# Rebalancing the butterfly folding, the first context split and the PE table loads between GpSimd, VectorE and TensorE around the expert sweep

A Trainium2 kernel in raw Bass, reviewed for correctness before it was run.

## The reference

~~~python
import numpy as np
import jax
import jax.numpy as jnp
def _softmax(x, axis=-1):
    return jax.nn.softmax(x, axis=axis)
def _gelu(x):
    return jax.nn.gelu(x, approximate=True)
def _silu(x):
    return jax.nn.silu(x)
def _sigmoid(x):
    return jax.nn.sigmoid(x)
def _layernorm(x, axis=-1, eps=1e-05):
    m = jnp.mean(x, axis=axis, keepdims=True)
    v = jnp.var(x, axis=axis, keepdims=True)
    return (x - m) / jnp.sqrt(v + eps)
def _scatter_add(tgt, idx, src, axis=0):
    return tgt.at[idx].add(src)
def _segment_sum(src, seg, n):
    return jax.ops.segment_sum(src, seg, n)
kernel_name = 'mk_flamingo_gated_d2_seqx_r4_202a75'
def setup_inputs(seed: int=0):
    np.random.seed(seed)
    _w = jnp.asarray
    def _rec_inputs():
        import jax
        import jax.numpy as jnp
        _rk = jax.random.key(seed)
        x = 7.22e-05 + 1 * jax.random.normal(jax.random.fold_in(_rk, 1), (4, 512, 256), jnp.float32)
        _lenS = 512 - jax.random.randint(jax.random.fold_in(_rk, 7), (4,), 0, max(1, 512 // 4) + 1, jnp.int32)
        _lenS2 = 512 - jax.random.randint(jax.random.fold_in(_rk, 8), (4,), 0, max(1, 512 // 4) + 1, jnp.int32)
        _ctx_1024P = jax.random.normal(jax.random.fold_in(_rk, 11), (4, 16, 256), jnp.float32)
        _ctx_1024c = jax.random.dirichlet(jax.random.fold_in(_rk, 511), 0.3 * jnp.ones((16,), jnp.float32), (4, 512))
        _ctx_1024t = jnp.einsum('bsk,bkd->bsd', _ctx_1024c, _ctx_1024P)
        _ctx_1024t = _ctx_1024t * jax.lax.rsqrt(jnp.mean(jnp.square(_ctx_1024t)) + 1e-12) * 0.953939
        ctx_1024 = 4.13588e-05 + 0.999923 * (_ctx_1024t + 0.3 * jax.random.normal(jax.random.fold_in(_rk, 611), (4, 512, 256), jnp.float32))
        _g = jax.random.normal(jax.random.fold_in(_rk, 9001), (2, 2), jnp.float32)
        _g = jnp.sign(_g) * jnp.maximum(jnp.abs(_g), 1.0) + (_g == 0) * 1.0
        g_xattn = _g[0]
        g_ffn = _g[1]
        return (x, ctx_1024, g_xattn, g_ffn)
    x, ctx_1024, g_xattn, g_ffn = _rec_inputs()
    def _L0_xattn_setup():
        import jax, jax.numpy as jnp
        import numpy as np
        D_EMB = 256
        N_HEADS = 16
        D_K = D_EMB // N_HEADS
        B, L = (4, 512)
        key = jax.random.key(seed)
        kx, kc, kq, kk, kv, ko = jax.random.split(key, 6)
        bound = float(np.sqrt(3.0 / D_EMB))
        uni = lambda k: jax.random.uniform(k, (D_EMB, D_EMB), jnp.float32, -bound, bound)
        return {'x': jax.random.normal(kx, (B, L, D_EMB), jnp.float32), 'context': jax.random.normal(kc, (B, L, D_EMB), jnp.float32), 'Wq': uni(kq), 'Wk': uni(kk), 'Wv': uni(kv), 'Wo': uni(ko)}
    _L0_xattn_all = _L0_xattn_setup()
    _L0_xattn_in = {k: v for k, v in _L0_xattn_all.items() if k in ('Wq', 'Wk', 'Wv', 'Wo')}
    del _L0_xattn_all
    def _L0_ffn_setup():
        import jax, jax.numpy as jnp
        import numpy as np
        HIDDEN = 256
        INTER = 1024
        N_EXPERTS = 8
        def geglu(x, w1, w2, w3):
            return jax.nn.gelu(x @ w1, approximate=False) * (x @ w2) @ w3
        key = jax.random.key(seed)
        ks = jax.random.split(key, 8)
        s = 0.02
        x = jax.random.normal(ks[0], (2, 512, HIDDEN), dtype=jnp.float32)
        w1s = jax.random.normal(ks[1], (HIDDEN, INTER), dtype=jnp.float32) * s
        w2s = jax.random.normal(ks[2], (HIDDEN, INTER), dtype=jnp.float32) * s
        w3s = jax.random.normal(ks[3], (INTER, HIDDEN), dtype=jnp.float32) * s
        W1 = jax.random.normal(ks[4], (N_EXPERTS, HIDDEN, INTER), dtype=jnp.float32) * s
        W2 = jax.random.normal(ks[5], (N_EXPERTS, HIDDEN, INTER), dtype=jnp.float32) * s
        W3 = jax.random.normal(ks[6], (N_EXPERTS, INTER, HIDDEN), dtype=jnp.float32) * s
        Wg = jax.random.normal(ks[7], (HIDDEN, N_EXPERTS), dtype=jnp.float32) * s
        return {'x': x, 'w1s': w1s, 'w2s': w2s, 'w3s': w3s, 'W1': W1, 'W2': W2, 'W3': W3, 'Wg': Wg}
    _L0_ffn_all = _L0_ffn_setup()
    _L0_ffn_in = {k: v for k, v in _L0_ffn_all.items() if k in ('w1s', 'w2s', 'w3s', 'W1', 'W2', 'W3', 'Wg')}
    del _L0_ffn_all
    def _L1_xattn_setup():
        import jax, jax.numpy as jnp
        import numpy as np
        D_MODEL = 256
        B, S = (4, 512)
        key = jax.random.key(seed)
        ks = jax.random.split(key, 10)
        s = 1.0 / np.sqrt(D_MODEL)
        return {'k': jax.random.normal(ks[0], (B, S, D_MODEL), jnp.float32), 'v': jax.random.normal(ks[1], (B, S, D_MODEL), jnp.float32), 'q': jax.random.normal(ks[2], (B, S, D_MODEL), jnp.float32), 'Wk': jax.random.normal(ks[3], (D_MODEL, D_MODEL), jnp.float32) * s, 'Wv': jax.random.normal(ks[4], (D_MODEL, D_MODEL), jnp.float32) * s, 'bv': jnp.zeros((D_MODEL,), jnp.float32), 'Wq': jax.random.normal(ks[5], (D_MODEL, D_MODEL), jnp.float32) * s, 'bq': jnp.zeros((D_MODEL,), jnp.float32), 'Wo': jax.random.normal(ks[6], (D_MODEL, D_MODEL), jnp.float32) * s, 'bo': jnp.zeros((D_MODEL,), jnp.float32)}
    _L1_xattn_all = _L1_xattn_setup()
    _L1_xattn_in = {k: v for k, v in _L1_xattn_all.items() if k in ('Wk', 'Wv', 'bv', 'Wq', 'bq', 'Wo', 'bo')}
    del _L1_xattn_all
    def _L1_ffn_setup():
        import jax, jax.numpy as jnp
        import numpy as np
        D_MODEL = 256
        EXPANSION = 4
        D_HIDDEN = D_MODEL * EXPANSION
        NUM_STAGES = int(np.log2(D_HIDDEN))
        def butterfly(y, weights, dim):
            lead = y.shape[:-1]
            for stage in range(weights.shape[0]):
                s = 2 ** stage
                nb = dim // (2 * s)
                yr = y.reshape(*lead, nb, 2, s)
                a = yr[..., 0, :]
                b = yr[..., 1, :]
                w = weights[stage].reshape(nb, s, 2, 2)
                na = w[..., 0, 0] * a + w[..., 0, 1] * b
                nb2 = w[..., 1, 0] * a + w[..., 1, 1] * b
                y = jnp.stack([na, nb2], axis=-2).reshape(*lead, dim)
            return y
        key = jax.random.key(seed)
        ks = jax.random.split(key, 6)
        B, S = (4, 512)
        x = jax.random.normal(ks[0], (B, S, D_MODEL), jnp.float32)
        W_exp = jax.random.normal(ks[1], (D_MODEL, D_HIDDEN), jnp.float32) * 0.02
        b_exp = jnp.zeros((D_HIDDEN,), jnp.float32)
        up_weights = jax.random.normal(ks[2], (NUM_STAGES, D_HIDDEN // 2, 2, 2), jnp.float32) * 0.02
        up_bias = jnp.zeros((D_HIDDEN,), jnp.float32)
        down_weights = jax.random.normal(ks[3], (NUM_STAGES, D_HIDDEN // 2, 2, 2), jnp.float32) * 0.02
        W_con = jax.random.normal(ks[4], (D_HIDDEN, D_MODEL), jnp.float32) * 0.02
        b_con = jnp.zeros((D_MODEL,), jnp.float32)
        down_bias = jnp.zeros((D_MODEL,), jnp.float32)
        return dict(x=x, W_exp=W_exp, b_exp=b_exp, up_weights=up_weights, up_bias=up_bias, down_weights=down_weights, W_con=W_con, b_con=b_con, down_bias=down_bias)
    _L1_ffn_all = _L1_ffn_setup()
    _L1_ffn_in = {k: v for k, v in _L1_ffn_all.items() if k in ('W_exp', 'b_exp', 'up_weights', 'up_bias', 'down_weights', 'W_con', 'b_con', 'down_bias')}
    del _L1_ffn_all
    return {'x': x, 'ctx_1024': ctx_1024, 'g_xattn': g_xattn, 'g_ffn': g_ffn, 'L0_xattn_Wq': _L0_xattn_in['Wq'], 'L0_xattn_Wk': _L0_xattn_in['Wk'], 'L0_xattn_Wv': _L0_xattn_in['Wv'], 'L0_xattn_Wo': _L0_xattn_in['Wo'], 'L0_ffn_w1s': _L0_ffn_in['w1s'], 'L0_ffn_w2s': _L0_ffn_in['w2s'], 'L0_ffn_w3s': _L0_ffn_in['w3s'], 'L0_ffn_W1': _L0_ffn_in['W1'], 'L0_ffn_W2': _L0_ffn_in['W2'], 'L0_ffn_W3': _L0_ffn_in['W3'], 'L0_ffn_Wg': _L0_ffn_in['Wg'], 'L1_xattn_Wk': _L1_xattn_in['Wk'], 'L1_xattn_Wv': _L1_xattn_in['Wv'], 'L1_xattn_bv': _L1_xattn_in['bv'], 'L1_xattn_Wq': _L1_xattn_in['Wq'], 'L1_xattn_bq': _L1_xattn_in['bq'], 'L1_xattn_Wo': _L1_xattn_in['Wo'], 'L1_xattn_bo': _L1_xattn_in['bo'], 'L1_ffn_W_exp': _L1_ffn_in['W_exp'], 'L1_ffn_b_exp': _L1_ffn_in['b_exp'], 'L1_ffn_up_weights': _L1_ffn_in['up_weights'], 'L1_ffn_up_bias': _L1_ffn_in['up_bias'], 'L1_ffn_down_weights': _L1_ffn_in['down_weights'], 'L1_ffn_W_con': _L1_ffn_in['W_con'], 'L1_ffn_b_con': _L1_ffn_in['b_con'], 'L1_ffn_down_bias': _L1_ffn_in['down_bias']}
def reference(x, ctx_1024, g_xattn, g_ffn, L0_xattn_Wq, L0_xattn_Wk, L0_xattn_Wv, L0_xattn_Wo, L0_ffn_w1s, L0_ffn_w2s, L0_ffn_w3s, L0_ffn_W1, L0_ffn_W2, L0_ffn_W3, L0_ffn_Wg, L1_xattn_Wk, L1_xattn_Wv, L1_xattn_bv, L1_xattn_Wq, L1_xattn_bq, L1_xattn_Wo, L1_xattn_bo, L1_ffn_W_exp, L1_ffn_b_exp, L1_ffn_up_weights, L1_ffn_up_bias, L1_ffn_down_weights, L1_ffn_W_con, L1_ffn_b_con, L1_ffn_down_bias):
    import jax
    import jax.numpy as jnp
    def _L0_xattn_ref(x, context, Wq, Wk, Wv, Wo):
        import jax, jax.numpy as jnp
        import numpy as np
        D_EMB = 256
        N_HEADS = 16
        D_K = D_EMB // N_HEADS
        B, L = (4, 512)
        b, length, d = x.shape
        Q = (x @ Wq.T).reshape(b, length, N_HEADS, D_K).swapaxes(-2, -1)
        K = (context @ Wk.T).reshape(b, length, N_HEADS, D_K).swapaxes(-2, -1)
        V = (context @ Wv.T).reshape(b, length, N_HEADS, D_K).swapaxes(-2, -1)
        qk = jnp.einsum('blih,bljh->blij', Q, K) / jnp.sqrt(jnp.asarray(D_K, x.dtype))
        attn = jax.nn.softmax(qk, axis=-1)
        valued = jnp.einsum('blij,bljh->blih', attn, V)
        concat = valued.swapaxes(-2, -1).reshape(b, length, d)
        return concat @ Wo.T
    def _L0_ffn_ref(x, w1s, w2s, w3s, W1, W2, W3, Wg):
        import jax, jax.numpy as jnp
        import numpy as np
        HIDDEN = 256
        INTER = 1024
        N_EXPERTS = 8
        def geglu(x, w1, w2, w3):
            return jax.nn.gelu(x @ w1, approximate=False) * (x @ w2) @ w3
        B, T, C = x.shape
        xf = x.reshape(-1, C)
        shared = geglu(xf, w1s, w2s, w3s)
        logits = xf @ Wg
        idx = jnp.argmax(logits, axis=-1)
        final = jnp.zeros_like(xf)
        for e in range(N_EXPERTS):
            y = geglu(xf, W1[e], W2[e], W3[e])
            final = final + jnp.where((idx == e)[:, None], y, 0.0)
        return (shared + final).reshape(B, T, C)
    def _L1_xattn_ref(k, v, q, Wk, Wv, bv, Wq, bq, Wo, bo):
        import jax, jax.numpy as jnp
        import numpy as np
        D_MODEL = 256
        B, S = (4, 512)
        kp = jnp.einsum('bsd,ed->bse', k, Wk)
        vp = jnp.einsum('bsd,ed->bse', v, Wv) + bv
        qp = jnp.einsum('bsd,ed->bse', q, Wq) + bq
        scale = 1.0 / jnp.sqrt(jnp.float32(kp.shape[-1]))
        scores = jnp.einsum('bqd,bkd->bqk', qp, kp) * scale
        probs = jax.nn.softmax(scores, axis=-1)
        ctx = jnp.einsum('bqk,bkd->bqd', probs, vp)
        return jnp.einsum('bqd,ed->bqe', ctx, Wo) + bo
    def _L1_ffn_ref(x, W_exp, b_exp, up_weights, up_bias, down_weights, W_con, b_con, down_bias):
        import jax, jax.numpy as jnp
        import numpy as np
        D_MODEL = 256
        EXPANSION = 4
        D_HIDDEN = D_MODEL * EXPANSION
        NUM_STAGES = int(np.log2(D_HIDDEN))
        def butterfly(y, weights, dim):
            lead = y.shape[:-1]
            for stage in range(weights.shape[0]):
                s = 2 ** stage
                nb = dim // (2 * s)
                yr = y.reshape(*lead, nb, 2, s)
                a = yr[..., 0, :]
                b = yr[..., 1, :]
                w = weights[stage].reshape(nb, s, 2, 2)
                na = w[..., 0, 0] * a + w[..., 0, 1] * b
                nb2 = w[..., 1, 0] * a + w[..., 1, 1] * b
                y = jnp.stack([na, nb2], axis=-2).reshape(*lead, dim)
            return y
        h = jnp.einsum('bsd,dh->bsh', x, W_exp) + b_exp
        h = butterfly(h, up_weights, D_HIDDEN)
        h = jax.nn.gelu(h + up_bias, approximate=False)
        h = butterfly(h, down_weights, D_HIDDEN)
        y = jnp.einsum('bsh,hd->bsd', h, W_con) + b_con
        return y + down_bias
    x = x + jnp.tanh(g_xattn[0]) * _L0_xattn_ref(_layernorm(x, axis=-1), ctx_1024, L0_xattn_Wq, L0_xattn_Wk, L0_xattn_Wv, L0_xattn_Wo)
    x = x + jnp.tanh(g_ffn[0]) * _L0_ffn_ref(_layernorm(x, axis=-1), L0_ffn_w1s, L0_ffn_w2s, L0_ffn_w3s, L0_ffn_W1, L0_ffn_W2, L0_ffn_W3, L0_ffn_Wg)
    x = x + jnp.tanh(g_xattn[1]) * _L1_xattn_ref(ctx_1024, ctx_1024, _layernorm(x, axis=-1), L1_xattn_Wk, L1_xattn_Wv, L1_xattn_bv, L1_xattn_Wq, L1_xattn_bq, L1_xattn_Wo, L1_xattn_bo)
    x = x + jnp.tanh(g_ffn[1]) * _L1_ffn_ref(_layernorm(x, axis=-1), L1_ffn_W_exp, L1_ffn_b_exp, L1_ffn_up_weights, L1_ffn_up_bias, L1_ffn_down_weights, L1_ffn_W_con, L1_ffn_b_con, L1_ffn_down_bias)
    return x
_drawn_inputs = setup_inputs
def setup_inputs(seed=0):
    import zlib
    import numpy as np
    out = dict(_drawn_inputs(seed))
    spreads = {'g_ffn': (-1.0, 0.6),
     'L1_xattn_bv': (0.0, 0.1),
     'L1_xattn_bq': (0.0, 0.519),
     'L1_xattn_bo': (0.0, 0.1),
     'L1_ffn_b_exp': (0.0, 0.1),
     'L1_ffn_up_bias': (0.0, 0.1),
     'L1_ffn_b_con': (0.0, 0.1),
     'L1_ffn_down_bias': (0.0, 0.1)}
    factors = {}
    for name, (base, spread) in spreads.items():
        noise = np.random.default_rng([zlib.crc32(name.encode()), seed]).standard_normal(out[name].shape)
        drawn = base * np.exp(spread * noise) if base else spread * noise
        out[name] = jnp.asarray(drawn.astype(out[name].dtype))
    for name, factor in factors.items():
        out[name] = (out[name] * factor).astype(out[name].dtype)
    return out
~~~

## The kernel before

This version passed the check below.

Parts that the change does not touch are left out, as marked.

~~~python
from contextlib import ExitStack
import numpy as np
import concourse.bass as bass
from concourse import mybir
F32 = mybir.dt.float32
F32R = mybir.dt.float32r
I32 = mybir.dt.int32
U32 = mybir.dt.uint32
ALU = mybir.AluOpType
ACT = mybir.ActivationFunctionType
AX = mybir.AxisListType
P = 128
B, L, D = 4, 512, 256
T = B * L // P
TB = L // P
KD = D // P
NH = 16
DK = D // NH
F = 1024
KF = F // P
NE = 8
NT = T + NE - 1
SLOTS = 3
WS = 3 * KD * F
LOW, HIGH = 7, 3
EPS = 1e-5
# ... lines 27 to 30 left out
def build(nc, x, ctxT, gates, wq0, wkv0, wo0, wg, wexp, wk1, wv1, wq1, wo1, bv1, bq1, bo1,
          weT, be, upw, upb, dnw, wc, bc, db, out):
    with ExitStack() as ctx:
        start, twins = {}, {}
        def sb(name, shape, dt=F32):
            start[name] = (nc.sbuf_base + 31) // 32 * 32
            return ctx.enter_context(nc.sbuf_tensor(name, shape, dt))
        def f32r(v):
# ... lines 39 to 41 left out
            return bass.AP(tensor=twins[t.name], offset=v.offset, ap=[list(a) for a in v.ap])
        def rounded(v):
            return f32r(v).bitcast(F32)
        def sem(name):
            return ctx.enter_context(nc.semaphore(name))
        xs = nc.dram_tensor("sorted_rows", (NT * P, D), F32).ap()
        ys = nc.dram_tensor("expert_rows", (NT * P, D), F32).ap()
        X = sb("X", [P, T, D])
        XN2 = sb("XN2", [P, T, D])
        SLOT = sb("SLOT", [P, SLOTS, WS])
# ... lines 52 to 54 left out
        WG = sb("WG", [P, KD, NE])
# ... lines 56 to 59 left out
        BIAS = sb("BIAS", [P, 4, D])
        BQ = sb("BQ", [P, KD])
        IDENT = sb("IDENT", [P, P])
        ABOVE = sb("ABOVE", [P, P])
        ONES = sb("ONES", [P, P])
        MHALF = sb("MHALF", [P, 1])
        GATE = sb("GATE", [P, 4])
        TG = sb("TG", [P, 4])
        IOTA8 = sb("IOTA8", [P, NE])
        IOTAM = sb("IOTAM", [P, T])
        IOTAT = sb("IOTAT", [1, NT])
        IOTAI = sb("IOTAI", [P, NE + T + NT], I32)
        PRODQ = sb("PRODQ", [P, DK * DK * NH])
        PRODV = sb("PRODV", [P, DK * DK * NH])
        SHARED = sb("SHARED", [P, 2 * F])
        CTX = SHARED[:, 0:2 * KD * P].rearrange("p (r k t) -> p r k t", r=2, k=KD)
        PR = SHARED[:, 2 * KD * P:2 * KD * P + 2 * D].rearrange("p (r d) -> p r d", r=2)
        KV = SHARED[:, 2 * KD * P + 2 * D:2 * F].rearrange("p (r d) -> p r d", r=2)
        XN = sb("XN", [P, D])
        XH = sb("XH", [P, D])
        XT = sb("XT", [P, KD, P])
        SC = sb("SC", [P, D])
        AO = sb("AO", [P, D])
        AT = sb("AT", [P, KD, P])
        X2T = sb("X2T", [P, KD, P])
        ST = sb("ST", [P, 2, 6])
        MV = sb("MV", [P, 2, 4])
        SM = sb("SM", [P, 2, DK])
        RI = sb("RI", [P, DK])
        LG = sb("LG", [P, NE])
        TOP = sb("TOP", [P, NE])
        TOPI = sb("TOPI", [P, NE], U32)
        TOPF = sb("TOPF", [P, 1])
        G = sb("G", [P, F])
        HA = sb("HA", [P, KF, P])
        OH = sb("OH", [P, T, NE])
        RANK = sb("RANK", [P, T, NE])
        LESS = sb("LESS", [P, NE, NE])
        CMP = sb("CMP", [P, NE * T])
        NTE = sb("NTE", [P, NE])
        BASE = sb("BASE", [P, NE])
        POSF = sb("POSF", [P, T])
        POS = sb("POS", [P, T], U32)
        EI = sb("EI", [1, NT])
        GE = sb("GE", [1, NT, NE])
        SUM2 = sb("SUM2", [1, SLOTS, NT])
        TAB = sb("TAB", [1, 1 + SLOTS, NT], I32)
        BASEI = sb("BASEI", [1, NE], I32)
        flatA = PRODQ[:, :]
        flatV = PRODV[:, :]
        XS = sb("XS", [P, 2, D])
        XST = sb("XST", [P, 2, KD, P])
        HB = SHARED[:, :].rearrange("p (r f) -> p r f", r=2)
        HBT = HA
        YS = sb("YS", [P, D])
        COEF = flatA.rearrange("p (r k c) -> p r k c", r=2, c=4)
        WEFF = flatA[:, 0:KD * F].rearrange("p (k f) -> p k f", k=KD)
        MDN = flatA[:, KD * F:2 * KD * F].rearrange("p (c d) -> p c d", c=KF)
        Z = flatV[:, 0:KF * D].rearrange("p (c d) -> p c d", c=KF)
        EB = flatV[:, KF * D:KF * D + 2 * F].rearrange("p (r f) -> p r f", r=2)
        W1P = D + 1
        x2 = XN2[:, :, :].rearrange("p t d -> p (t d)")
        RT = x2[:, 0:KF * W1P].rearrange("p (c d) -> p c d", c=KF)
        EC = x2[:, KF * W1P:KF * W1P + F]
        WET = sb("WET", [P, KF, W1P])
        CTXB = WET[:, :, :].rearrange("p c d -> p (c d)")[:, 0:KD * L].rearrange("p (k t) -> p k t", k=KD)
        HIC = sb("HIC", [P, 2, HIGH, 4, 4])
        UPB = sb("UPB", [P, KF])
        TMPH = sb("TMPH", [P, 4, W1P])
        TMP = TMPH[:, :, :].rearrange("p a b -> p (a b)")
        BH = sb("BH", [P, KF])
        sf = SLOT[:, :, :].rearrange("p s w -> p (s w)")
        at = [0]
        def part(n):
            at[0] += n
            return sf[:, at[0] - n:at[0]]
        XN3T = part(KD * L).rearrange("p (k t) -> p k t", k=KD)
        XN4T = part(KD * L).rearrange("p (k t) -> p k t", k=KD)
        QT = part(KD * L).rearrange("p (k t) -> p k t", k=KD)
        K1T = part(KD * L).rearrange("p (k t) -> p k t", k=KD)
        V1 = part(TB * D).rearrange("p (t d) -> p t d", t=TB)
        PS = part(2 * L).rearrange("p (r t) -> p r t", r=2)
        PT = part(L).rearrange("p (k t) -> p k t", k=TB)
        XNC = part(TB * D).rearrange("p (r d) -> p r d", r=TB)
        CC = part(D)
        CT = part(D).rearrange("p (k t) -> p k t", k=KD)
        H4 = part(KF * L).rearrange("p (c t) -> p c t", c=KF)
        TO = part(D)
        TY = part(D)
        YG = part(TB * D).rearrange("p (t d) -> p t d", t=TB)
        XN3TL, XN4TL, QTL, K1TL = [part(KD * L).rearrange("p (k t) -> p k t", k=KD) for _ in range(4)]
        PTL = part(L).rearrange("p (k t) -> p k t", k=TB)
        assert at[0] <= SLOTS * WS
        V1L = SHARED[:, 0:TB * D].rearrange("p (t d) -> p t d", t=TB)
        CTL = SHARED[:, TB * D:TB * D + D].rearrange("p (k t) -> p k t", k=KD)
        CTXL = WKV0[:, :, :].rearrange("p a b -> p (a b)").rearrange("p (k t) -> p k t", k=KD)
# ... lines 156 to 159 left out
        WEFFL = [G[:, :], HA[:, :, :].rearrange("p k t -> p (k t)")]
        MDNL = x2[:, 0:KF * D].rearrange("p (c d) -> p c d", c=KF)
        HF = [v.rearrange("p r d -> p (r d)") for v in (XS[:, :, :], XST[:, :, :, :].rearrange("p r k t -> p r (k t)"))]
        H4L = flatV.rearrange("p (c t) -> p c t", c=KF)
        NM = sb("NM", [P, 1])
        NMS = sb("NMS", [P, 2])
        SU = sb("SU", [P, 2])
        RC = sb("RC", [P, 1])
        STC = sb("STC", [P, TB, 6])
        MVC = sb("MVC", [P, TB, 2])
        VE = sb("VE", [P, TB])
        RS = sb("RS", [P, TB])
        BCD = sb("BCD", [P, D])
        PB = [ctx.enter_context(nc.psum_tensor(f"bank{i}", [P, 512], F32)) for i in range(8)]
# ... lines 174 to 194 left out
        scattered = sem("scattered")
        slot_uses = sem("slot_uses")
        bnames = """sT_done sT_sb b_h1 b_h2 b_gelu b_mult hT_done hT_a hT_d by_done by_sb""".split()
        e = {n: sem(n) for n in bnames}
        xs_in = [sem("xs_in0"), sem("xs_in1")]
        ys_out = sem("ys_out")
        pool = sem("pool")
        coef_in = [sem("coef_in0"), sem("coef_in1")]
        e_up = sem("e_up")
        rt_ps = sem("rt_ps")
        rt_sb = sem("rt_sb")
        rt_high = sem("rt_high")
        z_high = sem("z_high")
        wm_ps = sem("wm_ps")
        wm_high = sem("wm_high")
        wm_sb = sem("wm_sb")
        low_parts = sem("low_parts")
        ctx_split = sem("ctx_split")
        h4_high = sem("h4_high")
        h4_split = sem("h4_split")
        gathered = sem("gathered")
        x2_added = sem("x2_added")
        ctx_in = sem("ctx_in")
        cnames = """c_stats c_agg c_eps c_rstd c_xn c_xT c_xT_hi c_xT_sb sc_done nmax nmax_s p_done pT_done pT_hi pT_sb
        av_done rinv c_ready cT_done cT_hi cT_sb out_done tmp_o x3_ready fin_ready""".split()
# ... lines 220 to 226 left out
        LAG = 4
        PAUSE = 7
# ... lines 229 to 231 left out
        def sweep(eng, step, count, lags, start, ahead=0, pause=None, at_pause=None):
            def tiles(j, par, t):
                def of(n):
                    if t is not None and not 0 <= t - n < count:
                        return None
# ... lines 237 to 253 left out
        def num(jp):
            return 2 * jp[0] + jp[1]
        def first(jp, n):
            return isinstance(jp[0], int) and num(jp) < n
        def ring_before(b, n):
            if isinstance(b, int) and b == 0:
                return n // 2
            return 9 * b - 6 + (n - 6 if isinstance(b, int) and b == B else n) // 2
        def norm_c(b):
            return 0 if isinstance(b, int) and b == 0 else 2 * b - 1
        def norm_d(b):
            return 2 * b - 1 if isinstance(b, int) and b == B else 2 * b
        def pair(v, r):
            return v[:, :, 2 * r * P:(2 * r + 2) * P].rearrange("p k (q t) -> p k q t", q=2)
        def flipped_bank(r):
            return PB[5 * r][:, :].rearrange("p (q k t) -> p k q t", q=2, k=KD)
        FOLD = [PB[n] for n in (6, 7, 1, 2)]
        def sweep_cd(eng, step):
            step(0, True, False, True)
            with eng.Fori(1, B - 1) as b:
                step(b, True, True, True)
            step(B - 1, True, True, False)
            step(B, False, True, False)
        @block.sync
        def _(sp):
            def load_tile(j, par):
                t = 2 * j + par
                if not (isinstance(j, int) and j == 0):
                    sp.wait_ge(tile_in[par], 32 * j)
                    sp.wait_ge(s["kv_done"], t - 1)
                sp.dma_start(X[:, t, :], x[bass.ds(t * P, P), :]).then_inc(tile_in[par], 16)
                sp.dma_start(CTX[:, par, :, :],
                             ctxT[:, bass.ds(t * P, P)].rearrange("(k p) t -> p k t", p=P))\
                    .then_inc(tile_in[par], 16)
            load_tile(0, 0)
            for w, src in ((WQ0, wq0), (WKV0, wkv0)):
                sp.dma_start(w[:, :, :], src.rearrange("(k p) n -> p k n", p=P)).then_inc(w_in, 16)
            load_tile(0, 1)
            for w, src in ((WO0, wo0), (WG, wg)):
                sp.dma_start(w[:, :, :], src.rearrange("(k p) n -> p k n", p=P)).then_inc(wg_in, 16)
            sp.dma_start(GATE[:, :], gates.partition_broadcast(P)).then_inc(wg_in, 16)
            sp.dma_start(SLOT[:, 2, :], wexp[NE]).then_inc(slot_in[2], 16)
            with sp.Fori(1, T // 2) as j:
                load_tile(j, 0)
                load_tile(j, 1)
            for w, src in ((WK1, wk1), (WV1, wv1), (WQ1, wq1), (WO1, wo1)):
                sp.dma_start(w[:, :, :], src.rearrange("(k p) n -> p k n", p=P)).then_inc(c_in, 16)
            for n, src in enumerate((bv1, bo1, bc, db)):
                sp.dma_start(BIAS[:, n, :], src.partition_broadcast(P)).then_inc(c_in, 16)
            with nc.allow_non_contiguous_dma("biases and coefficients by partition"):
                sp.dma_start(BQ[:, :], bq1.rearrange("(k p) -> p k", p=P)).then_inc(c_in, 16)
                sp.dma_start(UPB[:, :], upb.rearrange("(k p) -> p k", p=P)).then_inc(c_in, 16)
                for n, src in enumerate((upw, dnw)):
                    sp.dma_start(HIC[:, n, :, :, :], src[LOW:LOW + HIGH].rearrange(
                        "s (q p) c -> p s q c", p=P)).then_inc(c_in, 16)
                sp.dma_start(WET[:, :, 0:D], weT.rearrange("(c p) d -> p c d", p=P)).then_inc(c_in, 16)
                sp.dma_start(WET[:, :, D:W1P], be.rearrange("(c p o) -> p c o", p=P, o=1))\
                    .then_inc(c_in, 16)
            sp.dma_start(SLOT[:, 0, :], wexp[0]).then_inc(slot_in[0], 16)
            sp.dma_start(SLOT[:, 1, :], wexp[1]).then_inc(slot_in[1], 16)
            sp.wait_ge(s["y_done"], T)
            sp.dma_start(SLOT[:, 2, :], wexp[2]).then_inc(slot_in[2], 16)
            sp.wait_ge(tables, 1)
            for n in range(SLOTS, NE):
                base = sp.value_load(BASEI[0:1, n - 2:n - 1], min_val=1, max_val=NT + 1)
                sp.wait_ge(slot_uses, base)
                sp.dma_start(SLOT[:, n % SLOTS, :], wexp[n]).then_inc(slot_in[n % SLOTS], 16)
            sp.wait_ge(rt_ps, KF)
            def load_ctx(b):
                sp.dma_start(CTXB, ctxT[:, bass.ds(b * L, L)].rearrange("(k p) t -> p k t", p=P))\
                    .then_inc(ctx_in, 16)
            load_ctx(0)
            def outputs(b):
                for q in range(TB):
                    tile = b * TB + q
                    sp.wait_ge(c["fin_ready"], tile + 1)
                    sp.dma_start(out[bass.ds(tile * P, P), :], X[:, tile, :]).then_inc(stored, 16)
            def context_used(b):
                for n in (2, 3):
# ... lines 333 to 343 left out
        def _(gp):
# ... lines 345 to 358 left out
            for r0 in range(0, NT, T):
                n = min(T, NT - r0)
                gp.dma_start(xs[r0 * P:(r0 + n) * P, :].rearrange("(t p) d -> p t d", p=P),
                             PRODV[:, 0:n * D].rearrange("p (t d) -> p t d", t=n)).then_inc(zeroed, 16)
            def step(of):
                if (t3 := of(3)) is not None:
                    gp.wait_ge(s["ln2_eps"], num(t3) + 1)
# ... lines 366 to 371 left out
                if (t1 := of(1)) is not None:
# ... lines 373 to 375 left out
                    if first(t1, 1):
                        gp.wait_ge(zeroed, 32)
                    for hf in range(2):
                        if not first(t1, 1):
# ... lines 380 to 384 left out
                        v = spread(v.rearrange("p (o h j) -> p o h j", o=1, j=DK), 1, DK)
                        gp.tensor_tensor(o, pr, v, ALU.mult).then_inc(s["av_prod"], 1)
                        gp.wait_ge(s["av_prod"], 2 * n + hf + 1)
                        gp.tensor_tensor(o[:, :, :, 0:DK // 2], o[:, :, :, 0:DK // 2], o[:, :, :, DK // 2:DK],
                                         ALU.add).then_inc(s["av_half"], 1)
            sweep_a(gp, step)
            gp.wait_ge(zeroed, 32)
            gp.wait_ge(pos_ready, 1)
            gp.wait_ge(s["xn2_kept"], T)
# ... lines 394 to 412 left out
            load_coef(1)
            gp.dma_start(Z, wc.rearrange("(c p) d -> p c d", p=P)).then_inc(zeroed, 16)
            bufs = [EB[:, 0, :], EB[:, 1, :], EC]
            def low(n, src, dst):
                down, _, k = stages[n]
                w = 2 ** k
# ... lines 419 to 431 left out
                if n + 2 < len(stages):
                    load_coef(n + 2)
                run(gp.tensor_tensor(oa, oa, t[0], ALU.add))
                run(gp.tensor_tensor(ob, ob, t[1], ALU.add))
            def eye(dst):
                settle()
                run(gp.memset(dst, 0.0))
                settle()
                v = dst.rearrange("p (c m) -> p c m", c=KF)
                run(gp.affine_select(out=v, in_=v, compare_op=ALU.not_equal, fill=1.0, base=0,
                                     pattern=[[0, KF], [-1, P]], channel_multiplier=1))
            def high(n, m, width, stage):
                bit = stage
                for q in range(4):
                    c0 = ((q >> bit) << (bit + 1)) | (q & ((1 << bit) - 1))
                    c1 = c0 | (1 << bit)
                    cf = [HIC[:, n, stage, q, i:i + 1] for i in range(4)]
                    if n:
                        cf[1], cf[2] = cf[2], cf[1]
                    settle()
                    for i, (src, k) in enumerate(((c0, 0), (c1, 1), (c0, 2), (c1, 3))):
                        run(gp.tensor_scalar(TMPH[:, i, 0:width], m[:, src, :], cf[k], None, ALU.mult))
                    settle()
                    run(gp.tensor_tensor(m[:, c0, :], TMPH[:, 0, 0:width], TMPH[:, 1, 0:width], ALU.add))
                    run(gp.tensor_tensor(m[:, c1, :], TMPH[:, 2, 0:width], TMPH[:, 3, 0:width], ALU.add))
            eye(bufs[0])
            for n in range(LOW):
                low(n, bufs[n % 2], bufs[1 - n % 2])
            settle()
            gp.nop().then_inc(e_up, 1)
            eye(bufs[0])
            order = [0, 2]
            for n in range(LOW):
                low(LOW + n, bufs[order[n % 2]], bufs[order[1 - n % 2]])
            gp.wait_ge(c_in, 16 * 14)
            gp.wait_ge(zeroed, 48)
            for st in reversed(range(HIGH)):
                high(1, Z, D, st)
            settle()
            gp.nop().then_inc(z_high, 1)
            gp.wait_ge(rt_sb, KF)
            for st in range(HIGH):
                high(0, RT, W1P, st)
            settle()
            run(gp.tensor_tensor(BH[:, :], RT[:, :, D], UPB[:, :], ALU.add))
            settle()
            gp.nop().then_inc(rt_high, 1)
            def split(full, lo):
                settle()
                run(gp.tensor_copy(f32r(lo), full))
                settle()
                run(gp.tensor_tensor(f32r(lo), full, rounded(lo), ALU.subtract))
                settle()
                run(gp.tensor_tensor(f32r(full), full, rounded(lo), ALU.subtract))
            def flat(v):
                return v.rearrange("p k t -> p (k t)")
            def split_ctx(b):
                gp.wait_ge(ctx_in, 16 * b + 16)
                split(flat(CTXB), flat(CTXL))
                settle()
                gp.nop().then_inc(ctx_split, 1)
            split_ctx(0)
            gp.wait_ge(ys_out, 16 * NT)
            def gather(b):
                if b:
                    gp.wait_ge(x2_added, TB * b)
                for q in range(TB):
                    t = TB * b + q
                    gp.indirect_dma_start(out=YG[:, q, :], out_offset=None, in_=ys,
                                          in_offset=bass.IndirectOffsetOnAxis(ap=POS[:, t:t + 1], axis=0))\
                        .then_inc(gathered, 16)
            def roots(g):
                gp.wait_ge(c["c_eps"], TB * (g + 1))
                gp.tensor_tensor(RS[:, :], VE[:, :], spread(MHALF[:, :], 1, TB), ALU.pow)\
# ... lines 506 to 519 left out
        def _(pe):
            def product(dst, lhs, rhs, chunks, signal=None):
                for k in range(chunks):
                    last = pe.matmul(dst, lhs(k), rhs(k), start=(k == 0), stop=(k == chunks - 1))
                if signal is not None:
                    last.then_inc(signal, 1)
            def flip(bank, src, signal, n=KD):
                for k in range(n):
                    last = pe.transpose(bank[:, k * P:(k + 1) * P], src[:, k * P:(k + 1) * P], IDENT[:, :])
# ... lines 529 to 534 left out
            def up_half(t3, hf):
                n = 2 * num(t3) + hf
                for bank, w, done, free in ((PB[6], W1, "h1_done", "gelu_done"),
# ... lines 538 to 540 left out
                    for q in range(4):
                        m = 4 * hf + q
                        product(bank[:, q * P:(q + 1) * P], lambda k: w[:, k, m * P:(m + 1) * P],
                                lambda k: X2T[:, k, :], KD, s[done] if q == 3 else None)
            def step(of):
                t0, t3, t4 = of(0), of(3), of(4)
                if t3 is not None:
# ... lines 548 to 601 left out
                for t in range(T - 1):
                    last = pe.matmul(PB[1][:, (t + 1) * NE:T * NE].rearrange("p (t e) -> p t e", e=NE), ONES[:, :],
                                     spread(OH[:, t:t + 1, :], 1, T - 1 - t), start=False, stop=(t == T - 2))
                last.then_inc(rank_ps, 1)
                for t in range(T):
                    last = pe.matmul(PB[4][:, 0:NE], ONES[:, :], OH[:, t, :], start=(t == 0), stop=(t == T - 1))
                last.then_inc(rank_ps, 1)
            sweep_a(pe, step)
            pe.wait_ge(tables, 1)
            pe.wait_ge(s["y_added"], T)
            def step_b(of):
                t0, t1, t2 = of(0), of(1), of(2)
                if t2 is not None:
                    n2 = num(t2)
                    for r, free in enumerate(("hT_a", "hT_d")):
                        pe.wait_ge(e["b_mult"], 2 * n2 + 1 + r)
                        if not first(t2, 1):
                            pe.wait_ge(e[free], n2)
                        flip(PB[5 + r], HB[:, t2[1], r * 512:(r + 1) * 512], e["hT_done"], 4)
                if t0 is not None:
                    n = num(t0)
                    pe.wait_ge(xs_in[t0[1]], 16 * t0[0] + 16)
                    if not first(t0, 1):
                        pe.wait_ge(e["sT_sb"], n)
                    flip(PB[0], XS[:, t0[1], :], e["sT_done"])
                if t1 is not None:
                    n = num(t1)
                    slot, *counts = [pe.value_load(TAB[0:1, r, bass.ds(n, 1)], min_val=lo, max_val=hi)
                                     for r, (lo, hi) in enumerate([(0, SLOTS - 1)] + SLOTS * [(16, 64)])]
                    for k in range(SLOTS):
                        pe.wait_ge(slot_in[k], counts[k])
                    pe.wait_ge(e["sT_sb"], n + 1)
                    for hf in range(2):
                        for bank, at, done, free in ((PB[1 + hf], 0, "b_h1", "b_gelu"),
                                                     (PB[3 + hf], KD * F, "b_h2", "b_mult")):
                            if not first(t1, 1):
                                pe.wait_ge(e[free], 2 * n + hf - 1)
                            product(bank[:, :], lambda k: XST[:, t1[1], k, :],
                                    lambda k: SLOT[:, bass.ds(slot, 1), at + k * F + hf * 512:
                                                   at + k * F + hf * 512 + 512].rearrange("p o f -> p (o f)"),
                                    KD, e[done])
                if t2 is not None:
                    slot = pe.value_load(TAB[0:1, 0, bass.ds(n2, 1)], min_val=0, max_val=SLOTS - 1)
                    pe.wait_ge(e["hT_a"], n2 + 1)
                    pe.wait_ge(e["hT_d"], n2 + 1)
                    if not first(t2, 1):
                        pe.wait_ge(e["by_sb"], n2)
                    product(PB[7][:, 0:D], lambda k: HBT[:, k, :],
                            lambda k: SLOT[:, bass.ds(slot, 1), 2 * KD * F + k * D:
                                           2 * KD * F + (k + 1) * D].rearrange("p o f -> p (o f)"),
                            KF, slot_uses)
            def fold_up():
                pe.wait_ge(e_up, 1)
                pe.wait_ge(c_in, 16 * 14)
                pe.wait_ge(e["sT_sb"], 2 * PAUSE)
                pe.wait_ge(e["by_sb"], 2 * PAUSE - 2)
                for m in range(KF):
                    if m >= 2:
                        pe.wait_ge(rt_sb, m - 1)
                    product(PB[0 if m % 2 == 0 else 7][:, 0:W1P], lambda k: EB[:, 1, m * P:(m + 1) * P],
                            lambda k: WET[:, m, :], 1, rt_ps)
# ... lines 663 to 691 left out
            def values(r):
                def make(bank, full):
                    for h in range(2):
                        q = 2 * r + h
# ... lines 696 to 711 left out
            def keys_values(b):
                pe.wait_ge(ctx_split, b + 1)
                for m in range(KD):
                    fill(b, m, wide(WK1, WK1L, m, CTXB, CTXL))
# ... lines 716 to 787 left out
            def fold_down():
# ... lines 789 to 803 left out
                pe.wait_ge(wm_sb, 2 * KF)
            pe.wait_ge(c_in, 16 * 14)
            fold_down()
            pe.wait_ge(low_parts, 3 * 4 * KD)
            keys_values(0)
            for r in range(2):
# ... lines 810 to 812 left out
        def _(act):
            act.wait_ge(wg_in, 48)
            act.activation(TG[:, :], GATE[:, :], ACT.Tanh).then_inc(tanh_s, 1)
            def step(of):
                t0, t1, t3, t4 = of(0), of(1), of(3), of(4)
                def gelu(hf):
# ... lines 819 to 858 left out
            def load_rows(jp):
                act.dma_start(XS[:, jp[1], :], xs[bass.ds(num(jp) * P, P), :]).then_inc(xs_in[jp[1]], 16)
            act.wait_ge(scattered, 16 * T)
            load_rows((0, 0))
            load_rows((0, 1))
            def step_b(of):
                t0, t1, t2 = of(0), of(1), of(2)
                if t2 is not None:
                    n2 = num(t2)
                    act.wait_ge(e["hT_done"], 2 * n2 + 1)
                    act.activation(HBT[:, 0:4, :].rearrange("p k t -> p (k t)"), PB[5][:, :], ACT.Copy)\
                        .then_inc(e["hT_a"], 1)
# ... lines 871 to 979 left out
        def _(dve):
            def hold(signal, value):
                dve.wait_ge(signal, value)
                if not isinstance(value, int):
                    dve.sem_inc(held, 1)
            def step(of):
                t0, t1, t2, t3, t4 = of(0), of(1), of(2), of(3), of(4)
                if t1 is not None:
# ... lines 988 to 991 left out
                    dve.tensor_tensor(
                        prod,
                        spread(PB[1][:, 0:D].rearrange("p (i o h) -> p i o h", i=DK, o=1), 2, DK),
                        spread(KV[:, par, 0:D].rearrange("p (o j h) -> p o j h", o=1, j=DK), 1, DK),
                        ALU.mult).then_inc(s["qk_prod"], 1)
                if t4 is not None:
                    if isinstance(t4[0], int) and num(t4) == T - 1:
# ... lines 999 to 1008 left out
                if t3 is not None:
# ... lines 1010 to 1013 left out
                    dve.scalar_tensor_tensor(X[:, n3, :], PB[5][:, 0:D], TG[:, 0:1], X[:, n3, :],
                                             ALU.mult, ALU.add).then_inc(s["x1_ready"], 1)
                if t0 is not None:
                    n0 = num(t0)
# ... lines 1018 to 1030 left out
                if t1 is not None:
                    dve.wait_ge(s["rowmax"], n + 1)
                    dve.tensor_tensor(SC[:, :].rearrange("p (i j) -> p i j", i=DK),
                                      SC[:, :].rearrange("p (i j) -> p i j", i=DK),
                                      spread(SM[:, 0, :].rearrange("p (i o) -> p i o", o=1), 2, DK),
                                      ALU.subtract).then_inc(s["shifted"], 1)
                for tt, r, nm in ((t3, 1, "ln2"), (t0, 0, "ln1")):
                    if tt is not None:
# ... lines 1039 to 1041 left out
                if t2 is not None:
                    n2 = num(t2)
                    dve.wait_ge(s["exp_done"], n2 + 1)
                    dve.tensor_reduce(SM[:, 1, :], PR[:, t2[1], :].rearrange("p (i j) -> p i j", i=DK),
                                      AX.X, ALU.add).then_inc(s["sums"], 1)
                if t3 is not None:
# ... lines 1048 to 1051 left out
                    dve.tensor_scalar(XH[:, :], X[:, n3, :], MV[:, 1, 0:1], MV[:, 1, 3:4],
                                      ALU.subtract, ALU.mult).then_inc(s["xn2_ready"], 1)
                if t0 is not None:
                    dve.wait_ge(s["ln1_rstd"], n0 + 1)
                    if not first(t0, 1):
                        dve.wait_ge(s["xT_done"], n0)
                    dve.tensor_scalar(XN[:, :], X[:, n0, :], MV[:, 0, 0:1], MV[:, 0, 3:4],
                                      ALU.subtract, ALU.mult).then_inc(s["xn_ready"], 1)
                if t2 is not None:
                    dve.wait_ge(s["sums"], n2 + 1)
                    dve.reciprocal(RI[:, :], SM[:, 1, :]).then_inc(s["recip"], 1)
                    if not first(t2, 1):
                        dve.wait_ge(s["aT_done"], n2)
                    aov = AO[:, :].rearrange("p (i h) -> p i h", i=DK)
                    for hf in range(2):
                        H2 = NH // 2
                        dve.wait_ge(s["av_half"], 2 * n2 + hf + 1)
                        dve.tensor_reduce(
                            aov[:, :, hf * H2:(hf + 1) * H2],
# ... lines 1071 to 1075 left out
                if t2 is not None:
                    dve.wait_ge(s["av_read"], 2 * n2 + 2)
                    dve.wait_ge(s["recip"], n2 + 1)
                    dve.tensor_tensor(aov, aov, spread(RI[:, :].rearrange("p (i o) -> p i o", o=1), 2, NH),
                                      ALU.mult).then_inc(s["a_ready"], 1)
                if t3 is not None:
                    hold(s["lg_sb"], n3 + 1)
                    dve.max(TOP[:, :], LG[:, :]).then_inc(s["top_ok"], 1)
                if t4 is not None:
                    n4 = num(t4)
                    dve.wait_ge(s["y_done"], n4 + 1)
                    dve.scalar_tensor_tensor(X[:, n4, :], PB[2][:, 0:D], TG[:, 2:3], X[:, n4, :],
                                             ALU.mult, ALU.add).then_inc(s["y_added"], 1)
                if t3 is not None:
                    if first(t3, 1):
# ... lines 1091 to 1096 left out
                    dve.tensor_scalar(OH[:, n3, :], IOTA8[:, :], TOPF[:, :], None, ALU.is_equal)\
                        .then_inc(s["oh_ok"], 1)
            def mult(t, hf):
                n = 2 * num(t) + hf
                dve.wait_ge(s["gelu_done"], n + 1)
# ... lines 1102 to 1143 left out
            sweep_a(dve, step)
            def step_b(of):
                t1, t2 = of(1), of(2)
                if t2 is not None:
                    n = num(t2)
                    dve.wait_ge(e["hT_done"], 2 * n + 2)
                    dve.tensor_copy(HBT[:, 4:8, :].rearrange("p k t -> p (k t)"), PB[6][:, :])\
                        .then_inc(e["hT_d"], 1)
                if t1 is not None:
                    n = num(t1)
                    for hf in range(2):
                        dve.wait_ge(e["b_gelu"], 2 * n + hf + 1)
                        dve.wait_ge(e["b_h2"], 2 * n + hf + 1)
                        if not first(t1, 2):
                            dve.wait_ge(e["hT_done"], 2 * n - 2)
                        dve.tensor_tensor(HB[:, t1[1], hf * 512:(hf + 1) * 512], PB[3 + hf][:, :],
                                          G[:, hf * 512:(hf + 1) * 512], ALU.mult).then_inc(e["b_mult"], 1)
            def split_weights():
                dve.wait_ge(c_in, 16 * 14)
                n = 0
                for w, los in ((WK1, WK1L), (WV1, WV1L), (WQ1, WQ1L), (WO1, WO1L)):
                    for k in range(KD):
                        full, lo = w[:, k, :], los[k]
                        dve.tensor_copy(f32r(lo), full).then_inc(low_parts, 1)
                        dve.wait_ge(low_parts, 3 * n + 1)
                        dve.tensor_tensor(f32r(lo), full, rounded(lo), ALU.subtract).then_inc(low_parts, 1)
                        dve.wait_ge(low_parts, 3 * n + 2)
                        dve.tensor_tensor(f32r(full), full, rounded(lo), ALU.subtract).then_inc(low_parts, 1)
                        n += 1
            sweep_b(dve, step_b, split_weights)
            dve.wait_ge(c_in, 16 * 14)
            dve.tensor_tensor(BCD[:, :], BIAS[:, 2, :], BIAS[:, 3, :], ALU.add).then_inc(bcd_ready, 1)
            def lower(lo, value, high, done):
                dve.tensor_tensor(f32r(lo), value, rounded(high), ALU.subtract).then_inc(done, 1)
            for n in range(KF):
                k, m0 = n // 4, 2 * (n % 4)
                dve.wait_ge(wm_high, n + 1)
                lower(WEFFL[k][:, m0 * P:(m0 + 2) * P], FOLD[n % 4][:, 0:2 * P],
                      WEFF[:, k, m0 * P:(m0 + 2) * P], wm_sb)
            for m in range(KF):
                dve.wait_ge(wm_high, KF + m + 1)
                lower(MDNL[:, m, :], FOLD[m % 4][:, 0:D], MDN[:, m, :], wm_sb)
            def lower_ring(b, n, lo, high):
                dve.wait_ge(ring_high[n % 2], 3 * b + n // 2 + 1)
                lower(lo, PB[6 + n % 2][:, :], high, ring_free[n % 2])
# ... lines 1189 to 1196 left out
            def lower_queries(b):
                for m in range(KD):
                    dve.wait_ge(ring_high[m % 2], 3 * b + 3)
                    dve.scalar_tensor_tensor(f32r(QTL[:, m, :]), PB[6 + m % 2][:, :], BQ[:, m:m + 1],
                                             rounded(QT[:, m, :]), ALU.add, ALU.subtract).then_inc(ring_free[m % 2], 1)
            def lower_rows(g, dst, lo):
                for r in range(2):
                    dve.wait_ge(c["c_xT_hi"], 2 * g + r + 1)
# ... lines 1205 to 1219 left out
            def norm_rows(t0, g):
# ... lines 1221 to 1223 left out
                for q in range(TB):
                    dve.tensor_scalar(XNC[:, q, :], X[:, t0 + q, :], MVC[:, q, 0:1], RS[:, q:q + 1],
                                      ALU.subtract, ALU.mult).then_inc(c["c_xn"], 1)
            def finish(b, q):
                m = TB * b - TB + q
# ... lines 1229 to 1235 left out
            def next_rows(b):
                dve.wait_ge(gathered, 16 * TB * b + 16 * TB)
                for q in range(TB):
                    dve.scalar_tensor_tensor(X[:, TB * b + q, :], YG[:, q, :], TG[:, 2:3], X[:, TB * b + q, :],
                                             ALU.mult, ALU.add).then_inc(x2_added, 1)
                hold(x2_added, TB * b + TB)
                norm_stats(TB * b, norm_c(b))
# ... lines 1243 to 1318 left out
def kernel(x, ctx_1024, g_xattn, g_ffn, L0_xattn_Wq, L0_xattn_Wk, L0_xattn_Wv, L0_xattn_Wo,
# ... lines 1320 to 1352 left out
    args = [nc.dram_tensor(k, v.shape, mybir.dt.from_np(v.dtype), kind="ExternalInput").ap()
            for k, v in arrays.items()]
    out = nc.dram_tensor("out", (B * L, D), F32, kind="ExternalOutput").ap()
# ... lines 1356 to 1359 left out
~~~

## The change

The change takes work off GpSimd's long serial chain. VectorE now applies the outermost high stage of the down butterfly to `Z`, one pair group in each of the first four steps of the expert sweep, and also splits the first context block into high and low float32r parts. TensorE reads its slot and count registers at the top of each expert step, so the loads no longer sit between the transposes and the products. The arithmetic is meant to stay identical.

~~~diff
--- before.py
+++ after.py
@@ -120,8 +120,9 @@
         W1P = D + 1
         x2 = XN2[:, :, :].rearrange("p t d -> p (t d)")
         RT = x2[:, 0:KF * W1P].rearrange("p (c d) -> p c d", c=KF)
         EC = x2[:, KF * W1P:KF * W1P + F]
+        TMPZ = x2[:, 0:4 * D].rearrange("p (a d) -> p a d", a=4)
         WET = sb("WET", [P, KF, W1P])
         CTXB = WET[:, :, :].rearrange("p c d -> p (c d)")[:, 0:KD * L].rearrange("p (k t) -> p k t", k=KD)
         HIC = sb("HIC", [P, 2, HIGH, 4, 4])
         UPB = sb("UPB", [P, KF])
@@ -203,8 +204,9 @@
         e_up = sem("e_up")
         rt_ps = sem("rt_ps")
         rt_sb = sem("rt_sb")
         rt_high = sem("rt_high")
+        z_first = sem("z_first")
         z_high = sem("z_high")
         wm_ps = sem("wm_ps")
         wm_high = sem("wm_high")
         wm_sb = sem("wm_sb")
@@ -266,8 +268,14 @@
         def pair(v, r):
             return v[:, :, 2 * r * P:(2 * r + 2) * P].rearrange("p k (q t) -> p k q t", q=2)
         def flipped_bank(r):
             return PB[5 * r][:, :].rearrange("p (q k t) -> p k q t", q=2, k=KD)
+        def high_pair(n, bit, q):
+            c0 = ((q >> bit) << (bit + 1)) | (q & ((1 << bit) - 1))
+            cf = [HIC[:, n, bit, q, i:i + 1] for i in range(4)]
+            if n:
+                cf[1], cf[2] = cf[2], cf[1]
+            return c0, c0 | (1 << bit), cf
         FOLD = [PB[n] for n in (6, 7, 1, 2)]
         def sweep_cd(eng, step):
             step(0, True, False, True)
             with eng.Fori(1, B - 1) as b:
@@ -440,15 +448,10 @@
                 v = dst.rearrange("p (c m) -> p c m", c=KF)
                 run(gp.affine_select(out=v, in_=v, compare_op=ALU.not_equal, fill=1.0, base=0,
                                      pattern=[[0, KF], [-1, P]], channel_multiplier=1))
             def high(n, m, width, stage):
-                bit = stage
                 for q in range(4):
-                    c0 = ((q >> bit) << (bit + 1)) | (q & ((1 << bit) - 1))
-                    c1 = c0 | (1 << bit)
-                    cf = [HIC[:, n, stage, q, i:i + 1] for i in range(4)]
-                    if n:
-                        cf[1], cf[2] = cf[2], cf[1]
+                    c0, c1, cf = high_pair(n, stage, q)
                     settle()
                     for i, (src, k) in enumerate(((c0, 0), (c1, 1), (c0, 2), (c1, 3))):
                         run(gp.tensor_scalar(TMPH[:, i, 0:width], m[:, src, :], cf[k], None, ALU.mult))
                     settle()
@@ -463,10 +466,10 @@
             order = [0, 2]
             for n in range(LOW):
                 low(LOW + n, bufs[order[n % 2]], bufs[order[1 - n % 2]])
             gp.wait_ge(c_in, 16 * 14)
-            gp.wait_ge(zeroed, 48)
-            for st in reversed(range(HIGH)):
+            gp.wait_ge(z_first, 6 * 4)
+            for st in reversed(range(HIGH - 1)):
                 high(1, Z, D, st)
             settle()
             gp.nop().then_inc(z_high, 1)
             gp.wait_ge(rt_sb, KF)
@@ -489,9 +492,8 @@
                 gp.wait_ge(ctx_in, 16 * b + 16)
                 split(flat(CTXB), flat(CTXL))
                 settle()
                 gp.nop().then_inc(ctx_split, 1)
-            split_ctx(0)
             gp.wait_ge(ys_out, 16 * NT)
             def gather(b):
                 if b:
                     gp.wait_ge(x2_added, TB * b)
@@ -610,10 +612,15 @@
             pe.wait_ge(tables, 1)
             pe.wait_ge(s["y_added"], T)
             def step_b(of):
                 t0, t1, t2 = of(0), of(1), of(2)
+                if t1 is not None:
+                    n = num(t1)
+                    slot, *counts = [pe.value_load(TAB[0:1, r, bass.ds(n, 1)], min_val=lo, max_val=hi)
+                                     for r, (lo, hi) in enumerate([(0, SLOTS - 1)] + SLOTS * [(16, 64)])]
                 if t2 is not None:
                     n2 = num(t2)
+                    slot2 = pe.value_load(TAB[0:1, 0, bass.ds(n2, 1)], min_val=0, max_val=SLOTS - 1)
                     for r, free in enumerate(("hT_a", "hT_d")):
                         pe.wait_ge(e["b_mult"], 2 * n2 + 1 + r)
                         if not first(t2, 1):
                             pe.wait_ge(e[free], n2)
@@ -625,10 +632,8 @@
                         pe.wait_ge(e["sT_sb"], n)
                     flip(PB[0], XS[:, t0[1], :], e["sT_done"])
                 if t1 is not None:
                     n = num(t1)
-                    slot, *counts = [pe.value_load(TAB[0:1, r, bass.ds(n, 1)], min_val=lo, max_val=hi)
-                                     for r, (lo, hi) in enumerate([(0, SLOTS - 1)] + SLOTS * [(16, 64)])]
                     for k in range(SLOTS):
                         pe.wait_ge(slot_in[k], counts[k])
                     pe.wait_ge(e["sT_sb"], n + 1)
                     for hf in range(2):
@@ -640,15 +645,14 @@
                                     lambda k: SLOT[:, bass.ds(slot, 1), at + k * F + hf * 512:
                                                    at + k * F + hf * 512 + 512].rearrange("p o f -> p (o f)"),
                                     KD, e[done])
                 if t2 is not None:
-                    slot = pe.value_load(TAB[0:1, 0, bass.ds(n2, 1)], min_val=0, max_val=SLOTS - 1)
                     pe.wait_ge(e["hT_a"], n2 + 1)
                     pe.wait_ge(e["hT_d"], n2 + 1)
                     if not first(t2, 1):
                         pe.wait_ge(e["by_sb"], n2)
                     product(PB[7][:, 0:D], lambda k: HBT[:, k, :],
-                            lambda k: SLOT[:, bass.ds(slot, 1), 2 * KD * F + k * D:
+                            lambda k: SLOT[:, bass.ds(slot2, 1), 2 * KD * F + k * D:
                                            2 * KD * F + (k + 1) * D].rearrange("p o f -> p (o f)"),
                             KF, slot_uses)
             def fold_up():
                 pe.wait_ge(e_up, 1)
@@ -1157,21 +1161,37 @@
                         if not first(t1, 2):
                             dve.wait_ge(e["hT_done"], 2 * n - 2)
                         dve.tensor_tensor(HB[:, t1[1], hf * 512:(hf + 1) * 512], PB[3 + hf][:, :],
                                           G[:, hf * 512:(hf + 1) * 512], ALU.mult).then_inc(e["b_mult"], 1)
+                t0 = of(0)
+                if t0 is not None and first(t0, 4):
+                    if num(t0) == 0:
+                        dve.wait_ge(c_in, 16 * 14)
+                        dve.wait_ge(zeroed, 48)
+                    first_stage(num(t0))
+            def split(n, full, lo):
+                dve.tensor_copy(f32r(lo), full).then_inc(low_parts, 1)
+                dve.wait_ge(low_parts, 3 * n + 1)
+                dve.tensor_tensor(f32r(lo), full, rounded(lo), ALU.subtract).then_inc(low_parts, 1)
+                dve.wait_ge(low_parts, 3 * n + 2)
+                return dve.tensor_tensor(f32r(full), full, rounded(lo), ALU.subtract)
             def split_weights():
                 dve.wait_ge(c_in, 16 * 14)
-                n = 0
-                for w, los in ((WK1, WK1L), (WV1, WV1L), (WQ1, WQ1L), (WO1, WO1L)):
+                for i, (w, los) in enumerate(((WK1, WK1L), (WV1, WV1L), (WQ1, WQ1L), (WO1, WO1L))):
                     for k in range(KD):
-                        full, lo = w[:, k, :], los[k]
-                        dve.tensor_copy(f32r(lo), full).then_inc(low_parts, 1)
-                        dve.wait_ge(low_parts, 3 * n + 1)
-                        dve.tensor_tensor(f32r(lo), full, rounded(lo), ALU.subtract).then_inc(low_parts, 1)
-                        dve.wait_ge(low_parts, 3 * n + 2)
-                        dve.tensor_tensor(f32r(full), full, rounded(lo), ALU.subtract).then_inc(low_parts, 1)
-                        n += 1
+                        split(KD * i + k, w[:, k, :], los[k]).then_inc(low_parts, 1)
+            def first_stage(q):
+                c0, c1, cf = high_pair(1, HIGH - 1, q)
+                for i, (src, k) in enumerate(((c0, 0), (c1, 1), (c0, 2), (c1, 3))):
+                    dve.tensor_scalar(TMPZ[:, i, :], Z[:, src, :], cf[k], None, ALU.mult).then_inc(z_first, 1)
+                dve.wait_ge(z_first, 6 * q + 4)
+                dve.tensor_tensor(Z[:, c0, :], TMPZ[:, 0, :], TMPZ[:, 1, :], ALU.add).then_inc(z_first, 1)
+                dve.tensor_tensor(Z[:, c1, :], TMPZ[:, 2, :], TMPZ[:, 3, :], ALU.add).then_inc(z_first, 1)
+                dve.wait_ge(z_first, 6 * q + 6)
             sweep_b(dve, step_b, split_weights)
+            dve.wait_ge(ctx_in, 16)
+            split(4 * KD, CTXB.rearrange("p k t -> p (k t)"), CTXL.rearrange("p k t -> p (k t)"))\
+                .then_inc(ctx_split, 1)
             dve.wait_ge(c_in, 16 * 14)
             dve.tensor_tensor(BCD[:, :], BIAS[:, 2, :], BIAS[:, 3, :], ALU.add).then_inc(bcd_ready, 1)
             def lower(lo, value, high, done):
                 dve.tensor_tensor(f32r(lo), value, rounded(high), ALU.subtract).then_inc(done, 1)
~~~

## The check

The check is the build for the chip, then a run in the instruction-level simulator with its race detector on. The run must end, and the outputs must be finite and agree with the reference within bounds. The ways it can end:

A. it passes
B. a data race: two accesses to the same memory (SBUF, PSUM or DRAM) that nothing orders, a PSUM bank conflict among them
C. a semaphore race: a wait that different increments can meet, or an increment or clear that is not ordered with a wait and can change what the wait sees
D. deadlock or hang: instructions wait on each other for ever, whether the build finds the cycle, the simulator stops, or the run times out
E. NaN or inf turns up in an output or on the way
F. wrong values: finite, but they differ from the reference by more than the check allows
G. a read of memory that was never written or still holds another tile's data, or an access out of bounds
H. the build refuses the kernel: no space, an operand or instruction that the hardware rules do not allow, or a check of the builder such as low-precision accumulation
I. the chip stops the program with an error

## The review, before the run

**`TMPZ` over `XN2` (least trust).** `TMPZ = x2[:, 0:4 * D]` covers columns 0–1023, which are rows of tiles 0–3 that the scatter DMAs read. VectorE waits only for `c_in` and `zeroed` 48 before writing there.
- `zeroed` 48 is the completion of the `Z` load, which GpSimd issues after its `xn2_kept` wait and, as the order suggests, after the scatters. If GpSimd issued that load before the scatters, VectorE could overwrite rows still being read.
- GpSimd's wait on `scattered` is in lines not shown. The earlier version needed the same order: `EC` (columns 2056–3079) is also inside `XN2`, GpSimd writes it in the down chain, and no visible line after the `Z` load waits for the scatters. That order most likely comes before the `Z` load, so `zeroed` 48 carries it.

**`TMPZ` against `RT` and `EC`.** `EC` starts at 2056, so it is disjoint. `RT` (0–2055) is filled only after `rt_ps`. Before `fold_up`, PE has waited for `b_mult` of tiles well past 3. VectorE raises those after `dve.wait_ge(z_first, 6 * q + 6)` of q = 3. Ordered.

**`z_first` counts.** Each q gives 4 multiplies and 2 adds.
- The waits are 6q+4 before the adds and 6q+6 before `TMPZ` is reused. The total is 24, and GpSimd waits for `6 * 4`.
- The adds overwrite `Z[c0]` and `Z[c1]` only after all four multiplies have read them.
- GpSimd drops its own `zeroed` 48 wait, but inherits it through `z_first`.

**Does `first(t0, 4)` fire four times?** It needs steps 0–3 to be peeled with integer `j`; two calls would leave GpSimd waiting at 12 of 24. The start value of `sweep_b` is not shown. However, PE's `step_b` tests `first(t2, 1)`, and tile 0 is `t2` only at step 2. That test has a purpose only if pair 1 is peeled too, which gives exactly steps 0–3.

**Cycle check.** VectorE at step 0 waits for the `Z` load, which needs `pos_ready` and `xn2_kept`, both settled in sweep A. It also waits for the 14 `c_in` DMAs, which SP issues before the expert loop. Neither depends on sweep B.

**Stage algebra.** With bit 2, `high_pair` gives c0 = q and c1 = q+4, with coefficients 1 and 2 swapped for the down weights. GpSimd then runs stages 1 and 0. The order 2, 1, 0 is kept.

**`low_parts`.** Eight weight splits give 24, which is PE's `3*4*KD`. The context split has n = 8, waits for 25 and 26, and signals `ctx_split` with its third operation. No value is skipped or shared.

**`ctx_split` with two producers.** VectorE gives 1. GpSimd's next increment needs `ctx_in` 32, which needs SP's second load after PE has consumed block 0, hence after PE's wait for 1. The increments are ordered.

**`CTXB` and `CTXL`.** `load_ctx(0)` follows `rt_ps` of KF, so PE has finished with `WET`; VectorE waits for `ctx_in` 16. `CTXL` lies on `WKV0`, last read in sweep A, before the PE signals VectorE consumed in sweep B. Of sweep B's signals, SP reaches `load_ctx(0)` using only `slot_uses` and `rt_ps`, both produced before VectorE leaves the sweep, so there is no cycle with `fold_down`.

**Earlier gather.** GpSimd now reaches `ys_out` without the context wait. `YG` is in slot 2, but `16 * NT` of `ys_out` follows every expert product and PE's slot-count waits.

**PE registers.** `slot` and `slot2` are distinct, `n` is set again before the t1 products, and the tables are constant by then. The number of loads is unchanged.

**Rules and numerics.** All VectorE operands start at partition 0 and are fp32, or float32r in the form the weight split already uses. There are no new buffers and one more semaphore. Differences should stay at rounding level.

Chances: A 86%, B 6%, C 1%, D 3%, E 0.5%, F 1.5%, G 0.5%, H 1%, I 0.5%.

Forecast: A

## The result

The version passed the check.

## Which parts matter

Each of these was run through the same check:

- the change without its part at lines 444 to 468 (from `bit = stage`) of the kernel before: failed with a data race ("RaceCondition: Single-core race (core 0) / READ(PRODV) without proper synchronization with prior op WRITE(PRODV) which is DVE instruction #447, but this READ is only synchronized with DVE instructions through #427. / Prior Instruction I-6803 : DVE TensorTensor wait:S[z_first]>=4 out=[dt.float32@PRODV_set:[[4096, 128], [1, 256]]] in=[dt.float32@XN2_set:[[4096, 128], [1, 256]], dt.float32@XN2_set+256:[[4096, 128], [1, 256]]] op=AluOpType.add  update:S[z_first]++1")

## Why

The riskiest handover is `Z`, which VectorE now changes before GpSimd does. `first_stage` makes six increments of `z_first` per call: four multiplies into `TMPZ` and two adds into `Z`. Four calls give 24, and GpSimd stands at `gp.wait_ge(z_first, 6 * 4)` before `high(1, Z, D, st)`. Its loop shrinks to `reversed(range(HIGH - 1))`, so each stage is applied once.

The run without lines 444 to 468 decides this place. GpSimd then keeps `gp.wait_ge(zeroed, 48)` and all three stages. That wait orders it after the DMA that loaded `Z`, but after none of VectorE's adds. The tool reported a `READ(PRODV)` not synchronized with a DVE write that waited on `S[z_first]>=4`. The value 4 is `6 * q + 4` at q = 0, and the inputs at `XN2_set` and `XN2_set+256` are `TMPZ` rows 0 and 1, so the write is the first add of the first call. The message does not name the reading engine; GpSimd's `high` on `Z` is the reader that fits. Even if ordered, that version would apply the outermost stage twice (not run).

GpSimd's dropped wait on the load is covered. `zeroed` takes two 16s from the zeroing DMAs, since NT = 23 is cut at 16, and a third from the `Z` load, making 48. VectorE waits for 48 before its first multiply, and GpSimd waits for VectorE.

Inside `first_stage`, `dve.wait_ge(z_first, 6 * q + 4)` puts the products in place before the adds, and the adds overwrite `Z[c0]` and `Z[c1]` only after every read. Program order alone is not to be relied on: the Trainium skill, page "VectorE: DVE Perf Modes", says a VectorE read straight after a VectorE write can see stale data without a semaphore. One instruction in between removed the effect there, and here at least one stands between each product and its add, but the page gives that as a measurement only. `6 * q + 6` guards the reuse of `TMPZ`.

The guard `first(t0, 4)` yields four calls only if tiles 0 to 3 are peeled with integer `j`. That the run ended confirms it, because nothing else in the printed code raises `z_first`; two calls would leave GpSimd waiting at 12 of 24.

`high_pair(1, HIGH - 1, q)` is the old expression moved out, with the swap of coefficients 1 and 2 still applied for the down weights. Stages 2, 1, 0 keep their order, now across two engines.

The context split uses n = 8 in `split`, so its waits are 25 and 26, above the 24 made by the weight split. Its third operation raises `ctx_split` rather than `low_parts`. An n that repeated an earlier index would let a wait pass on an old count (not run).

On TensorE the early loads rest on two details. The register for t2 is called `slot2`; with one name, the t2 load, which now comes after the t1 load, would replace the entry of t1, and the products of t1 would read the slot of t2, wrong where the two tiles use different slots (not run). `n = num(t1)` is also set again after the t0 branch has changed `n`. Without that, the wait `2 * n + hf - 1` would ask for the `b_gelu` of the very product that follows it in PE's code, and PE would stall (not run).

What the evidence does not settle: the context split, the register loads and the `TMPZ` overlay were not taken out one by one. The order between the scatters' reads of `XN2` and VectorE's writes lies in lines left out. The clean race report says it exists; it does not say which wait provides it.

## On a chip

The pass says nothing about how much time the move saves: by the skill page on SBUF, VectorE in a 2-port mode contends with GpSimd for the shared port pair, and VectorE with two SBUF inputs contends with a GpSimd instruction that reads SBUF, so the two engines may block each other. Whether float32r rounding of the context block on VectorE gives the same bits on a chip as in the simulator rests on nothing shown.

## The review in hindsight

The forecast was right. What decided it was the count of `z_first`, 4 + 2 per call and 24 in all against `6 * 4`, with the remark that GpSimd "inherits it through `z_first`". The partial run confirms that GpSimd needs the `z_first` wait to come after VectorE's adds; it does not test the inherited order after the load, since it kept the `zeroed` wait.

The argument for four calls, from `first(t2, 1)` back to two peeled pairs, was an inference about an unprinted start value, and the run's completion bears it out.

The place named as least trusted was `TMPZ` over `XN2`. No run isolates it, and the review left its order with the scatters as "most likely". The `Z` handover, which the run shows to be load-bearing, got only a short check. One small flaw: the review states as fact that SP's second context load comes after PE consumed block 0, though the lines holding that wait are not printed.

## What to carry to other kernels

When one step of an in-place chain moves to another engine, the next engine must wait for all the writes of the moved step; its old wait for the load can go if the moved step itself waits for the load. Here the old wait for the load alone gave a data race. Multiply the new increments per call by the number of calls that the guard really lets through, and compare with the wait. Remove the moved step from the old owner in the same edit.
